# A change to a kernel

A Trainium2 kernel in raw Bass. Each change is traced through the code before it is run; then its result is given, and at the end why.

## The inputs

From the reference program:

~~~python
kernel_name = 'mk_vit_tower_d1_tok_img768_r4_f8819a'
~~~

The reference program's inputs, by name, type and shape:

~~~text
x: float32 [64, 3, 224, 224]
L0_tok_W: float32 [192, 768]
L0_tok_b: float32 [192]
L0_attn_W_attn: float32 [576, 192]
L0_attn_W_out: float32 [192, 192]
L0_attn_lambda_q1: float32 [8]
L0_attn_lambda_k1: float32 [8]
L0_attn_lambda_q2: float32 [8]
L0_attn_lambda_k2: float32 [8]
L0_ffn_gate_w: float32 [192, 4]
L0_ffn_gate_b: float32 [4]
L0_ffn_gate_center: float32 [4]
L0_ffn_w1: float32 [4, 192, 768]
L0_ffn_b1: float32 [4, 768]
L0_ffn_w2: float32 [4, 768, 192]
L0_ffn_b2: float32 [4, 192]
~~~

## The kernel

This version passes the check below. Parts that the changes do not touch are left out, as marked.

~~~python
import math
from contextlib import ExitStack
import concourse.bass as bass
from concourse import mybir
from concourse.alu_op_type import AluOpType as ALU
F32 = mybir.dt.float32
BF16 = mybir.dt.bfloat16
I32 = mybir.dt.int32
ACT = mybir.ActivationFunctionType
AX = mybir.AxisListType
IMAGES, CHANNELS, PIXELS, PATCH = 64, 3, 224, 16
SIDE = PIXELS // PATCH
TOK = SIDE * SIDE
N = IMAGES * TOK
IN = CHANNELS * PATCH * PATCH
D = 192
HEADS, SUBS, HD = 12, 2, 8
DV = SUBS * HD
E, HID = 4, 768
EPS = 1e-5
LAMBDA_INIT = 0.8 - 0.6 * math.exp(-0.3 * 12)
SCALE = 1.0 / math.sqrt(HD)
KD = 96
ND = D // KD
KI = IN // 128
DG = D + E
GT = 7
GTOK = GT * 128
GROUPS = N // GTOK
STEPS = 2 * GT
QKV_HALF = 3 * D // 2
PE_HEADS = 9
TILE = 512
SLOTS = TILE // 128
# ... lines 35 to 39 left out
ALL_ROWS = SPARE_ROW + SPARE * TILE
# ... lines 41 to 43 left out
def wait(engine, sem, value, passed=None):
    if isinstance(value, int):
        if value > 0:
            engine.wait_ge(sem, value)
        return
    engine.wait_ge(sem, value)
    if passed is not None:
        engine.sem_inc(passed, 1)
def prepare(nc, sem, c, a, passed):
    with ExitStack() as ctx:
        def sb(name, shape, dt=F32):
            return ctx.enter_context(nc.sbuf_tensor(name, shape, dt))
        w_nat = sb("w_nat", [KD, ND, IN])
        wo_nat = sb("wo_nat", [KD, ND, D])
        gate = sb("gate", [KD, ND, E])
# ... lines 59 to 67 left out
        gbias = sb("gbias", [128, 2, E])
# ... lines 69 to 76 left out
        with nc.Block() as block:
            @block.sync
            def _(sp):
                sp.dma_start(w_nat[:], a["tok_W"].rearrange("(k p) i -> p k i", k=ND)).then_inc(loaded, 16)
                sp.dma_start(wo_nat[:], a["W_out"].rearrange("(k p) i -> p k i", k=ND)).then_inc(loaded, 16)
                sp.dma_start(gate[:], a["gate_w"].rearrange("(k p) e -> p k e", k=ND)).then_inc(loaded, 16)
                sp.dma_start(bcol[:], a["tok_b_col"]).then_inc(loaded, 16)
                sp.dma_start(c["WT"][:, :, 0:D], a["tok_WT"].rearrange("(k p) h -> p k h", k=KI)).then_inc(loaded, 16)
                sp.dma_start(c["bias"][:, 0:D], a["tok_b"].partition_broadcast(128)).then_inc(loaded, 16)
                sp.dma_start(c["WqkvT"][:], a["W_attnT"].rearrange("(k p) f -> p k f", k=ND)).then_inc(loaded, 16)
                sp.dma_start(c["WoT"][:, :, 0:D], a["W_outT"].rearrange("(k p) f -> p k f", k=ND)).then_inc(loaded, 16)
                for i, name in enumerate(("lambda_q1", "lambda_k1", "lambda_q2", "lambda_k2")):
                    sp.dma_start(lam[:, i, :], a[name].partition_broadcast(128)).then_inc(loaded, 16)
                sp.dma_start(gbias[:, 0, :], a["gate_b"].partition_broadcast(128)).then_inc(loaded, 16)
                sp.dma_start(gbias[:, 1, :], a["gate_center"].partition_broadcast(128)).then_inc(loaded, 16)
# ... lines 92 to 107 left out
            def _(dve):
                nc.vector.memset(mean_w[:], 1.0 / D).then_inc(mean_set, 1)
                dve.wait_ge(loaded, LOADS)
                nc.vector.tensor_copy(brep[:], bcol[:].unsqueeze(2).broadcast_to([KD, ND, 128])).then_inc(rep_set, 1)
                nc.vector.tensor_scalar(wo_nat[:], wo_nat[:], 1.0 - LAMBDA_INIT, None, ALU.mult).then_inc(scaled, 1)
                nc.vector.tensor_scalar(c["WoT"][:, :, 0:D], c["WoT"][:, :, 0:D], 1.0 - LAMBDA_INIT, None,
                                        ALU.mult).then_inc(scaled, 1)
                nc.vector.tensor_tensor(prod[:, 0, :], lam[:, 0, :], lam[:, 1, :], ALU.mult).then_inc(lam_step, 1)
                nc.vector.tensor_tensor(prod[:, 1, :], lam[:, 2, :], lam[:, 3, :], ALU.mult).then_inc(lam_step, 1)
                dve.wait_ge(lam_step, 2)
                nc.vector.reduce_sum(dots[:], prod[:], AX.X).then_inc(lam_step, 1)
                nc.vector.tensor_tensor(c["gbias"][:], gbias[:, 0, :], gbias[:, 1, :], ALU.subtract).then_inc(made, 1)
                dve.wait_ge(means, 1)
                nc.vector.tensor_tensor(gate0[:], gate[:], p_mean[:, 0:E].unsqueeze(1).broadcast_to([KD, ND, E]),
                                        ALU.subtract).then_inc(gate_less, 1)
                dve.wait_ge(lam_exp, 1)
                nc.vector.tensor_tensor(lam_d[:], edots[:, 1:2], edots[:, 0:1], ALU.subtract).then_inc(lam_step, 1)
                dve.wait_ge(lam_step, 4)
                nc.vector.tensor_scalar(c["neg_lambda"][:], lam_d[:], -LAMBDA_INIT, None, ALU.add).then_inc(made, 1)
                dve.wait_ge(folded, 1)
                nc.vector.tensor_copy(c["WT"][:, :, D:DG],
                                      p_fold[:, 0:KI * E].rearrange("p (k e) -> p k e", k=KI)).then_inc(made, 1)
                at = KI * E
                nc.vector.tensor_copy(c["WoT"][:, :, D:DG],
                                      p_fold[0:KD, at:at + ND * E].rearrange("p (k e) -> p k e", k=ND)).then_inc(made, 1)
                at += ND * E
                nc.vector.tensor_copy(c["bias"][:, D:DG], p_fold[:, at:at + E]).then_inc(made, 1)
# ... lines 135 to 139 left out
            def _(pe):
                pe.wait_ge(loaded, LOADS)
                pe.wait_ge(mean_set, 1)
                for k in range(ND):
                    mm = nc.tensor.matmul(p_mean[:, 0:E], mean_w[:], gate[:, k, :], start=k == 0, stop=k == ND - 1)
# ... lines 145 to 148 left out
                jobs = ([(w_nat, i * 128, 128) for i in range(KI)] + [(wo_nat, i * KD, KD) for i in range(ND)]
                        + [(brep, 0, 128)])
                for j, (w, at, m) in enumerate(jobs):
                    for k in range(ND):
                        mm = nc.tensor.matmul(p_fold[0:m, j * E:(j + 1) * E], w[:, k, at:at + m], gate0[:, k, :],
                                              start=k == 0, stop=k == ND - 1)
                mm.then_inc(folded, 1)
def attend(nc, sem, c, a, dram, passed):
    PATCH_AT, STATS_AT = 0, 0
# ... lines 158 to 169 stand in the diff
        def ps(name, shape):
# ... lines 171 to 178 stand in the diff
        xn = [sb(f"xn{i}", [128, D]) for i in range(2)]
        xnT = sb("xnT", [KD, ND, 128])
        qkv = [sb(f"qkv{i}", [128, 2, 3 * D // 2]) for i in range(GT)]
        qk_prod = sb("qk_prod", [128, HEADS * HEADS * DV])
        score = [sb(f"score{i}", [128, HEADS, HEADS, SUBS]) for i in range(2)]
        top_s = [sb(f"top_s{i}", [128, HEADS, SUBS]) for i in range(2)]
        less = [sb(f"less{i}", [128, HEADS, HEADS, SUBS]) for i in range(2)]
# ... lines 186 to 199 stand in the diff
        gate_b = sb("gate_sb", [128, GT, E])
        top = sb("top", [128, GT])
        order = sb("order", [128, 1, E])
        tied = sb("tied", [128, GT, E])
        first = sb("first", [128, GT, E])
        chosen = sb("chosen", [128, GT, E])
        chosen_b = sb("chosen_b", [128, GT, E], BF16)
        place = sb("place", [128, GT, E])
        place_c = sb("place_c", [128, GT, E])
        slot = [sb(f"slot{i}", [128, GT], I32) for i in range(2)]
        number = sb("number_f", [128, GT])
        p_h = ps("p_h", [128, 512])
        p_t = ps("p_t", [KD, ND, 256])
        p_qkv = ps("p_qkv", [128, 2, 512])
        p_y = ps("p_y", [128, 512])
        p_yT = ps("p_yT", [KD, ND, 256])
        p_o = ps("p_o", [128, 512])
# ... lines 217 to 230 stand in the diff
                "eps_h_done", "rstd_h_done", "gate_step", "gate_done", "top_e", "tied_done", "first_done", "chosen_f",
                "chosen_done", "rank_done", "place_done", "base_done", "placed", "slot_done", "number_set",
                "number_next", "constants"))
        class At:
            def __init__(self, i, u, lag):
                self.i, self.u = (i, u - lag) if u >= lag else (i - 1, u - lag + STEPS)
                self.tile = self.i * STEPS + self.u
                self.there = not isinstance(self.i, int) or (self.i >= 0 and self.tile < N // 128)
                self.two = self.u % 2
                self.slot = self.u % GT
                self.half = self.u // GT
                self.group = self.i * 2 + self.half
                self.last = self.slot == GT - 1
        def loop(engine, step):
            for i in range(2):
                for u in range(STEPS):
                    step(i, u)
# ... lines 248 to 255 stand in the diff
                def load(half, row):
                    for k in range(KI):
                        sp.dma_start(x_sb[half][:, k, :], a["xT"][k, :, bass.ds(row, GTOK)]).then_inc(x_loaded[half], 16)
                load(0, 0)
                load(1, GTOK)
                with sp.Fori(0, GROUPS // 2 - 1) as i:
                    row = [sp.snap(i * STEPS * 128 + (2 + n) * GTOK) for n in range(2)]
                    read = [sp.snap(i * STEPS + (1 + n) * GT) for n in range(2)]
                    for n in range(2):
                        wait(sp, patch_done, read[n], passed)
                        load(n, row[n])
            @block.tensor
            def _(pe):
                def step(i, u):
                    t = At(i, u, PATCH_AT)
                    if t.there:
                        if t.slot == 0:
                            pe.wait_ge(x_loaded[t.half], t.i * (16 * KI) + 16 * KI)
                        wait(pe, h0_done, t.tile)
                        for k in range(KI):
                            mm = nc.tensor.matmul(p_h[:, 0:DG], x_sb[t.half][:, k, t.slot * 128:(t.slot + 1) * 128],
                                                  c["WT"][:, k, :], start=k == 0, stop=k == KI - 1)
                        mm.then_inc(patch_done, 1)
                    t = At(i, u, OUT_AT)
                    if t.there:
                        pe.wait_ge(y_copied, t.tile + 1)
                        pe.wait_ge(y_rest, t.tile + 1)
                        wait(pe, yt_copied, t.tile)
                        for k in range(ND):
                            mm = nc.tensor.transpose(p_yT[:, k, 0:128], y[t.two][:, k * KD:(k + 1) * KD], c["ident"][:])
                        mm.then_inc(yt_done, 1)
                    t = At(i, u, NORM_AT)
                    if t.there:
                        pe.wait_ge(xn_done, t.tile + 1)
                        wait(pe, t_copied, t.tile)
                        for k in range(ND):
                            mm = nc.tensor.transpose(p_t[:, k, 0:128], xn[t.two][:, k * KD:(k + 1) * KD], c["ident"][:])
                        mm.then_inc(t_done, 1)
                    t = At(i, u, SUM_AT)
                    if t.there:
                        pe.wait_ge(av_done, t.tile + 1)
                        wait(pe, y_copied, t.tile)
                        for k in range(HEADS):
                            mm = nc.tensor.matmul(p_y[:, 0:PE_HEADS * DV], c["ident"][:], av_prod[t.two][:, 0:PE_HEADS, k, :],
                                                  start=k == 0, stop=k == HEADS - 1)
                        mm.then_inc(sum_done, 1)
                    t = At(i, u, QKV_AT)
                    if t.there:
                        pe.wait_ge(t_copied, t.tile + 1)
                        wait(pe, qkv_copied, t.tile)
# ... lines 306 to 310 left out
                        mm.then_inc(qkv_done, 1)
                    t = At(i, u, OUT_AT)
                    if t.there:
                        pe.wait_ge(yt_copied, t.tile + 1)
                        wait(pe, h1_done, t.tile)
                        for k in range(ND):
                            mm = nc.tensor.matmul(p_o[:, 0:DG], yT[:, k, :], c["WoT"][:, k, :],
                                                  start=k == 0, stop=k == ND - 1)
                        mm.then_inc(out_done, 1)
                    t = At(i, u, GATE_AT)
                    if t.there and t.last:
                        pe.wait_ge(chosen_done, t.group + 1)
                        wait(pe, base_done, t.group)
# ... lines 324 to 328 left out
                        for j in range(GT):
                            mm = nc.tensor.matmul(p_rank[:, GT * E:(GT + 1) * E], c["ones_b"][:], chosen_b[:, j, :],
                                                  start=j == 0, stop=j == GT - 1, skip_group_check=True)
                        mm.then_inc(rank_done, 1)
                loop(pe, step)
            @block.scalar
            def _(act):
                def step(i, u):
                    t = At(i, u, PROB_AT)
# ... lines 338 to 343 stand in the diff
                        wait(act, out_done, t.tile)
                        nc.scalar.copy(yT[:], p_yT[:, :, 0:128]).then_inc(yt_copied, 1)
                    t = At(i, u, NORM_AT)
                    if t.there:
# ... lines 348 to 356 stand in the diff
                        act.wait_ge(qkv_done, t.tile + 1)
                        wait(act, av_done, t.tile - GT + 1)
                        nc.scalar.copy(qkv[t.slot][:], p_qkv[:, :, 0:QKV_HALF]).then_inc(qkv_copied, 1)
                loop(act, step)
# ... lines 361 to 371 stand in the diff
                        q = flat[:, 0:D].rearrange("p (h f) -> p h f", h=HEADS).unsqueeze(2)
                        k = flat[:, D:2 * D].rearrange("p (h f) -> p h f", h=HEADS).unsqueeze(1)
                        dve.wait_ge(qkv_copied, t.tile + 1)
                        wait(dve, score_done, t.tile)
                        nc.vector.tensor_tensor(qk_prod[:].rearrange("p (h k f) -> p h k f", h=HEADS, k=HEADS),
                                                q.broadcast_to([128, HEADS, HEADS, DV]),
                                                k.broadcast_to([128, HEADS, HEADS, DV]), ALU.mult).then_inc(qk_done, 1)
                    t = At(i, u, PROB_AT)
                    if t.there:
# ... lines 381 to 431 stand in the diff
                        wait(dve, yt_done, t.tile - 1)
# ... lines 433 to 453 stand in the diff
                    g = t.group
                    dve.wait_ge(gate_done, g + 1)
                    nc.vector.reduce_max(top[:], gate_b[:], AX.X).then_inc(top_e, 1)
                    dve.wait_ge(top_e, g * 2 + 1)
                    nc.vector.tensor_tensor(tied[:], gate_b[:], top[:].unsqueeze(2).broadcast_to([128, GT, E]),
                                            ALU.is_ge).then_inc(tied_done, 1)
                    dve.wait_ge(tied_done, g + 1)
                    nc.vector.tensor_tensor(first[:], tied[:], order[:].broadcast_to([128, GT, E]),
                                            ALU.mult).then_inc(first_done, 1)
                    dve.wait_ge(first_done, g + 1)
                    nc.vector.reduce_max(top[:], first[:], AX.X).then_inc(top_e, 1)
                    dve.wait_ge(top_e, g * 2 + 2)
                    for out in (chosen, chosen_b):
                        last = nc.vector.tensor_tensor(out[:], first[:], top[:].unsqueeze(2).broadcast_to([128, GT, E]),
                                                       ALU.is_equal)
                    last.then_inc(chosen_done, 1)
                def put(t):
                    g = t.group
                    dve.wait_ge(rank_done, g + 1)
                    nc.vector.tensor_tensor(place[:], p_rank[:, 0:GT * E].rearrange("p (j e) -> p j e", j=GT),
                                            c["next_row"][:].unsqueeze(1).broadcast_to([128, GT, E]),
                                            ALU.add).then_inc(place_done, 1)
                    dve.wait_ge(place_done, g + 1)
                    nc.vector.tensor_tensor(c["next_row"][:], p_rank[:, GT * E:(GT + 1) * E], c["next_row"][:],
                                            ALU.add).then_inc(base_done, 1)
                    nc.vector.tensor_tensor(place_c[:], place[:], chosen[:], ALU.mult).then_inc(placed, 1)
                    dve.wait_ge(placed, g + 1)
                    with nc.allow_low_precision(reason="sums of whole numbers below 2^24"):
                        nc.vector.tensor_reduce(slot[t.half][:], place_c[:], AX.X, ALU.add).then_inc(slot_done, 1)
                dve.wait_ge(constants, 1 + E)
# ... lines 484 to 494 stand in the diff
                        wait(pool, top_done, t.tile + 1, passed)
                        wait(pool, exp_done, t.tile - 1, passed)
# ... lines 497 to 502 stand in the diff
                            wait(pool, number_next, t.group + 1, passed)
                            nc.gpsimd.tensor_copy(rows[t.half][:, :, DG:ROW], number[:].unsqueeze(2)).then_inc(number_set, 1)
                            wait(pool, number_set, t.group + 1, passed)
                            nc.gpsimd.tensor_scalar(number[:], number[:], float(GTOK), None, ALU.add)\
                                .then_inc(number_next, 1)
                            wait(pool, slot_done, t.group + 1, passed)
# ... lines 509 to 546 stand in the diff
                nc.gpsimd.tensor_copy(number[:], c["number"][:]).then_inc(number_next, 1)
                pool.wait_ge(constants, 1 + E)
                loop(pool, step)
                for u in range(STEPS):
                    pool.wait_ge(scattered[u], 16 * (GROUPS // 2))
def experts(nc, sem, c, a, dram, out, passed):
    with ExitStack() as ctx:
        def sb(name, shape, dt=F32):
            return ctx.enter_context(nc.sbuf_tensor("experts_" + name, shape, dt))
        def ps(name, p=128):
            return ctx.enter_context(nc.psum_tensor("experts_" + name, [p, 512], F32))
# ... lines 558 to 568 left out
        before = sb("before_t", [1, TILES])
# ... lines 570 to 576 left out
        w2 = [sb(f"w2_{u}", [128, KH, D]) for u in range(2)]
        b1 = [sb(f"b1_{u}", [128, KH]) for u in range(2)]
        b2 = [sb(f"b2_{u}", [128, D]) for u in range(2)]
        h1b2 = [sb(f"h1b2_{u}", [128, SLOTS, D]) for u in range(2)]
        token = [sb(f"token{u}", [128, SLOTS], I32) for u in range(2)]
        stats = sb("stats_e", [128, SLOTS, 6])
        mv = sb("mv_e", [128, SLOTS, 2])
        veps = sb("veps_e", [128, SLOTS])
        rstd = sb("rstd_e", [128, SLOTS])
        neg_half = sb("neg_half_e", [128, 1])
        xn = [sb(f"xn_e{u}", [128, SLOTS, D]) for u in range(2)]
# ... lines 588 to 591 left out
        p_h = [ps(f"p_he{i}") for i in range(4)]
# ... lines 593 to 599 left out
        (pad_set, iota_set, table_step, table_done, padded, stats_done, mv_done, eps_done, rstd_done, xn_done, t_done,
         t_copied, up_done, gelu_done, down_done, y_done, h1b2_done, token_done, half_set) = (sem("e_" + n) for n in names)
# ... lines 602 to 614 left out
        with nc.Block() as block:
            @block.sync
            def _(sp):
# ... lines 618 to 633 left out
                for e in range(E):
                    row = sp.value_load(fill_i[0:1, e:e + 1], min_val=0, max_val=ALL_ROWS - TILE)
# ... lines 636 to 640 left out
                with sp.Fori(0, TILES // 2 - 1) as i:
                    for u in range(2):
                        row, expert = tile_of(i * 2 + (2 + u))
                        downs = sp.snap(i * (2 * SLOTS) + (1 + u) * SLOTS)
                        tokens = sp.snap(i * 2 + (1 + u))
                        wait(sp, down_done, downs, passed)
                        wait(sp, token_done, tokens, passed)
                        load(u, row, expert)
            @block.gpsimd
            def _(pool):
                nc.gpsimd.memset(pad[:, :, 0:DG], 0.0)
                nc.gpsimd.memset(neg_half[:], -0.5)
                nc.gpsimd.memset(pad[:, :, DG:ROW], float(NO_TOKEN)).then_inc(pad_set, 1)
# ... lines 654 to 660 left out
                def normal(j, u):
                    wait(pool, mv_done, SLOTS * (j + 1), passed)
                    wait(pool, xn_done, SLOTS * j, passed)
                    nc.gpsimd.tensor_scalar(veps[:], mv[:, :, 1], EPS, None, ALU.add).then_inc(eps_done, 1)
                    wait(pool, eps_done, j + 1, passed)
                    nc.gpsimd.tensor_tensor(rstd[:], veps[:], neg_half[:].broadcast_to([128, SLOTS]),
                                            ALU.pow).then_inc(rstd_done, 1)
                    pool.wait_ge(w_loaded[u], round_of(j, u, WL))
                    if not (isinstance(j, int) and j < 2):
                        wait(pool, written[u], (j - u) * (8 * SLOTS), passed)
                    nc.gpsimd.tensor_tensor(h1b2[u][:], x_in[u][:, :, 0:D],
                                            b2[u][:].unsqueeze(1).broadcast_to([128, SLOTS, D]),
                                            ALU.add).then_inc(h1b2_done, 1)
                    nc.gpsimd.tensor_copy(token[u][:], x_in[u][:, :, DG]).then_inc(token_done, 1)
                def step(j, u):
                    if later(j):
                        normal(j + 1, 1 - u)
                    wait(pool, token_done, j + 1, passed)
                    for i in range(SLOTS):
                        wait(pool, y_done, SLOTS * j + i + 1, passed)
                        nc.gpsimd.indirect_dma_start(out, bass.IndirectOffsetOnAxis(ap=token[u][:, i:i + 1], axis=0),
                                                     y_out[u][:, i, :], None, bounds_check=N - 1,
                                                     oob_is_err=False).then_inc(written[u], 16)
# ... lines 684 to 688 left out
            def _(dve):
# ... lines 690 to 695 left out
                rows = c["next_row"][0:1, :]
                nc.vector.tensor_copy(fill_i[:], rows).then_inc(table_done, 1)
# ... lines 698 to 711 left out
                nc.vector.scalar_tensor_tensor(out=row_i[:], in0=offset[:], scalar=float(TILE), in1=first_row[:],
                                               op0=ALU.mult, op1=ALU.add).then_inc(table_done, 1)
                nc.vector.tensor_scalar(expert_i[:], which[:], float(E - 1), None, ALU.min).then_inc(table_done, 1)
                def normal(j, u):
                    wait(dve, x_loaded[u], round_of(j, u, XL))
                    for i in range(SLOTS):
                        nc.vector.bn_stats(stats[:, i, :], x_in[u][:, i, 0:D]).then_inc(stats_done, 1)
                    wait(dve, eps_done, j)
                    wait(dve, stats_done, SLOTS * (j + 1), passed)
                    for i in range(SLOTS):
                        nc.vector.bn_aggr(mv[:, i, :], stats[:, i, :]).then_inc(mv_done, 1)
                    dve.wait_ge(rstd_done, j + 1)
                    for i in range(SLOTS):
                        nc.vector.tensor_scalar(xn[u][:, i, :], x_in[u][:, i, 0:D], mv[:, i, 0:1], rstd[:, i:i + 1],
                                                ALU.subtract, ALU.mult).then_inc(xn_done, 1)
                def step(j, u):
                    if later(j):
                        normal(j + 1, 1 - u)
                    dve.wait_ge(h1b2_done, j + 1)
                    if not (isinstance(j, int) and j < 2):
                        dve.wait_ge(written[u], (j - u) * (8 * SLOTS))
                    for i in range(SLOTS):
                        dve.wait_ge(down_done, SLOTS * j + i + 1)
                        nc.vector.tensor_tensor(y_out[u][:, i, :], p_o[i % 2][:, 0:D], h1b2[u][:, i, :],
                                                ALU.add).then_inc(y_done, 1)
# ... lines 737 to 739 left out
            def _(act):
                def copy_t(j, u):
                    for k in range(ND):
                        act.wait_ge(t_done, ND * j + k + 1)
                        nc.scalar.copy(xnT[u][:, k, :], p_t[k][:]).then_inc(t_copied, 1)
                def step(j, u):
                    for m in range(KH):
                        act.wait_ge(up_done, KH * j + m + 1)
                        if m == 0:
                            act.wait_ge(w_loaded[u], round_of(j, u, WL))
                        nc.scalar.activation(hT[:, m, :], p_h[(KH * u + m) % 4][:], ACT.Gelu,
                                             bias=b1[u][:, m:m + 1]).then_inc(gelu_done, 1)
                    if later(j):
                        copy_t(j + 1, 1 - u)
# ... lines 754 to 756 left out
            def _(pe):
# ... lines 758 to 765 left out
                def step(j, u):
                    pe.wait_ge(w_loaded[u], round_of(j, u, WL))
                    pe.wait_ge(t_copied, ND * (j + 1))
                    for m in range(KH):
                        wait(pe, gelu_done, KH * j + m - 3)
                        for k in range(ND):
                            mm = nc.tensor.matmul(p_h[(KH * u + m) % 4][:], w1[u][:, k, m * 128:(m + 1) * 128],
                                                  xnT[u][:, k, :], start=k == 0, stop=k == ND - 1)
                        mm.then_inc(up_done, 1)
                    if later(j):
                        transposes(j + 1, 1 - u)
                    pe.wait_ge(gelu_done, KH * (j + 1))
                    for i in range(SLOTS):
                        wait(pe, y_done, SLOTS * j + i - 1)
                        for k in range(KH):
                            mm = nc.tensor.matmul(p_o[i % 2][:, 0:D], hT[:, k, i * 128:(i + 1) * 128], w2[u][:, k, :],
                                                  start=k == 0, stop=k == KH - 1)
                        mm.then_inc(down_done, 1)
                transposes(0, 0)
                loop(pe, step)
def build(nc, a, out):
    dram = {"rows": nc.dram_tensor("rows", [ALL_ROWS, ROW], F32, kind="Internal").ap()}
    with ExitStack() as ctx:
        def sb(name, shape, dt=F32):
            return ctx.enter_context(nc.sbuf_tensor(name, shape, dt))
        def in_phase(stack):
            return lambda name: stack.enter_context(nc.semaphore(name))
        c = {
            "ident": sb("ident", [128, 128]),
            "before": sb("before", [128, 128], BF16),
# ... lines 796 to 799 left out
            "bias": sb("bias", [128, DG]),
            "WqkvT": sb("WqkvT", [KD, ND, 3 * D]),
            "WoT": sb("WoT", [KD, ND, DG]),
            "neg_lambda": sb("neg_lambda", [128, 1]),
            "gbias": sb("gbias_c", [128, E]),
        }
        passed = ctx.enter_context(nc.semaphore("passed"))
# ... lines 807 to 838 left out
~~~

## The check

Each version is built for the chip and then run in the instruction-level simulator with its race detector on. The run must end, and the outputs must be finite and agree with the reference within bounds. A version can fail by a data race, a semaphore race, a deadlock, NaN or inf, wrong values, a read of memory that it has not written, or a refusal by the build. The simulator fills memory that was never written with NaN and refuses most reads of bytes that still belong to an earlier tile.

## Change 1, to the kernel above

~~~diff
--- before.py
+++ after.py
@@ -158,12 +158,12 @@
     NORM_AT, QKV_AT = 1, 1
     SCORE_AT = 2
     PROB_AT = 3
-    SUM_AT = 4
-    OUT_AT = 5
-    H1_AT = 6
-    GATE_AT = 7
-    PLACE_AT = 8
-    SCATTER_AT = 14
+    AV_AT = 4
+    SUM_AT = 5
+    OUT_AT = 6
+    H1_AT = 7
+    GATE_AT = 8
+    SCATTER_AT = 15
     with ExitStack() as ctx:
         def sb(name, shape, dt=F32):
             return ctx.enter_context(nc.sbuf_tensor("at_" + name, shape, dt))
@@ -171,8 +171,10 @@
             return ctx.enter_context(nc.psum_tensor("at_" + name, shape, F32))
         x_sb = [sb(f"x_sb{i}", [128, KI, GTOK]) for i in range(2)]
         h0_sb = [sb(f"h0_sb{i}", [128, DG]) for i in range(GT)]
-        stats = [sb(f"stats{i}", [128, 6]) for i in range(2)]
-        mv = [sb(f"mv{i}", [128, 2]) for i in range(2)]
+        neg_mean = [sb(f"neg_mean{i}", [128, 1]) for i in range(2)]
+        squares = [sb(f"squares{i}", [128, 1]) for i in range(2)]
+        shift = [sb(f"shift{i}", [128, 1]) for i in range(2)]
+        unread = [sb(f"unread{i}", [128, D]) for i in range(4)]
         veps = sb("veps", [128, 1])
         rstd = [sb(f"rstd{i}", [128, 1]) for i in range(2)]
         neg_half = sb("neg_half", [128, 1])
@@ -186,14 +188,14 @@
         expo = [sb(f"expo{i}", [128, HEADS, HEADS, SUBS]) for i in range(2)]
         den = sb("den", [128, HEADS, SUBS])
         inv = sb("inv", [128, HEADS, SUBS])
-        prob = sb("prob", [128, HEADS, HEADS, SUBS])
+        prob = [sb(f"prob{i}", [128, HEADS, HEADS, SUBS]) for i in range(2)]
         weight = sb("weight", [128, HEADS, HEADS])
         av_prod = [sb(f"av_prod{i}", [128, HEADS, HEADS, DV]) for i in range(2)]
         y = [sb(f"y{i}", [128, D]) for i in range(2)]
         yT = sb("yT", [KD, ND, 128])
         rows = [sb(f"rows{i}", [128, GT, ROW]) for i in range(2)]
-        stats_h = [sb(f"stats_h{i}", [128, 6]) for i in range(2)]
-        mv_h = [sb(f"mv_h{i}", [128, GT, 2]) for i in range(2)]
+        neg_mean_h = sb("neg_mean_h", [128, 1])
+        squares_h = [sb(f"squares_h{i}", [128, GT]) for i in range(2)]
         veps_h = sb("veps_h", [128, GT])
         rstd_h = sb("rstd_h", [128, GT])
         gate = sb("gate_s", [128, GT, E])
@@ -217,14 +219,14 @@
         p_rank = ps("p_rank", [128, 512])
         x_loaded = [sem(f"x_loaded{i}") for i in range(2)]
         scattered = [sem(f"scattered{i}") for i in range(STEPS)]
-        (patch_done, h0_done, stats_done, mv_done, eps_done, rstd_done, xn_done, t_done, t_copied, qkv_done, qkv_copied,
+        (patch_done, h0_done, mean_done, squares_done, eps_done, rstd_done, shift_done, xn_done, t_done, t_copied, qkv_done, qkv_copied,
          qk_done, score_done, top_done, less_done, exp_done, den_done, inv_done, neg_done, prob_done, weight_done,
-         av_done, sum_done, y_copied, y_rest, yt_done, yt_copied, out_done, h1_done, stats_h_done, mv_h_done) = (
+         av_done, sum_done, y_copied, y_rest, yt_done, yt_copied, out_done, h1_done, mean_h_done, squares_h_done) = (
             sem(n) for n in (
-                "patch_done", "h0_done", "stats_done", "mv_done", "eps_done", "rstd_done", "xn_done", "t_done", "t_copied",
+                "patch_done", "h0_done", "mean_done", "squares_done", "eps_done", "rstd_done", "shift_done", "xn_done", "t_done", "t_copied",
                 "qkv_done", "qkv_copied", "qk_done", "score_done", "top_done", "less_done", "exp_done", "den_done",
                 "inv_done", "neg_done", "prob_done", "weight_done", "av_done", "sum_done", "y_copied", "y_rest",
-                "yt_done", "yt_copied", "out_done", "h1_done", "stats_h_done", "mv_h_done"))
+                "yt_done", "yt_copied", "out_done", "h1_done", "mean_h_done", "squares_h_done"))
         (eps_h_done, rstd_h_done, gate_step, gate_done, top_e, tied_done, first_done, chosen_f, chosen_done, rank_done,
          place_done, base_done, placed, slot_done, number_set, number_next, constants) = (
             sem(n) for n in (
@@ -248,8 +250,8 @@
             with engine.Fori(2, GROUPS // 2) as i:
                 for u in range(STEPS):
                     step(i, u)
-            for u in range(STEPS):
-                step(GROUPS // 2, u)
+            for t in range(SCATTER_AT):
+                step(GROUPS // 2 + t // STEPS, t % STEPS)
         with nc.Block() as block:
             @block.sync
             def _(sp):
@@ -338,6 +340,12 @@
                     if t.there:
                         act.wait_ge(less_done, t.tile + 1)
                         nc.scalar.activation(expo[t.two][:], less[t.two][:], ACT.Exp, scale=SCALE).then_inc(exp_done, 1)
+                    t = At(i, u, NORM_AT)
+                    if t.there:
+                        act.wait_ge(shift_done, t.tile + 1)
+                        wait(act, t_done, t.tile - 1)
+                        nc.scalar.activation(xn[t.two][:], h0_sb[t.slot][:, 0:D], ACT.Identity, bias=shift[t.two][:],
+                                             scale=rstd[t.two][:]).then_inc(xn_done, 1)
                     t = At(i, u, OUT_AT)
                     if t.there:
                         act.wait_ge(yt_done, t.tile + 1)
@@ -348,9 +356,34 @@
                         act.wait_ge(t_done, t.tile + 1)
                         wait(act, qkv_done, t.tile)
                         nc.scalar.copy(xnT[:], p_t[:, :, 0:128]).then_inc(t_copied, 1)
+                    t = At(i, u, H1_AT)
+                    if t.there:
+                        row = rows[t.half][:, t.slot, 0:D]
+                        act.wait_ge(h1_done, t.tile + 1)
+                        wait(act, squares_h_done, t.tile)
+                        nc.scalar.activation(unread[0][:], row, ACT.Copy, scale=-1.0 / D, accum_out=neg_mean_h[:])\
+                            .then_inc(mean_h_done, 1)
+                    t = At(i, u, PATCH_AT)
+                    if t.there:
+                        act.wait_ge(h0_done, t.tile + 1)
+                        nc.scalar.activation(unread[1][:], h0_sb[t.slot][:, 0:D], ACT.Copy, scale=-1.0 / D,
+                                             accum_out=neg_mean[t.two][:]).then_inc(mean_done, 1)
+                    t = At(i, u, H1_AT)
+                    if t.there:
+                        if t.slot == 0:
+                            wait(act, eps_h_done, t.group - 1)
+                        act.wait_ge(mean_h_done, t.tile + 1)
+                        nc.scalar.activation(unread[2][:], row, ACT.Square, bias=neg_mean_h[:],
+                                             accum_out=squares_h[t.half][:, t.slot:t.slot + 1]).then_inc(squares_h_done, 1)
+                    t = At(i, u, PATCH_AT)
+                    if t.there:
+                        act.wait_ge(mean_done, t.tile + 1)
+                        nc.scalar.activation(unread[3][:], h0_sb[t.slot][:, 0:D], ACT.Square, bias=neg_mean[t.two][:],
+                                             accum_out=squares[t.two][:]).then_inc(squares_done, 1)
                     t = At(i, u, SUM_AT)
                     if t.there:
                         act.wait_ge(sum_done, t.tile + 1)
+                        wait(act, yt_done, t.tile - 1)
                         nc.scalar.copy(y[t.two][:, 0:PE_HEADS * DV], p_y[:, 0:PE_HEADS * DV]).then_inc(y_copied, 1)
                     t = At(i, u, QKV_AT)
                     if t.there:
@@ -361,11 +394,6 @@
             @block.vector
             def _(dve):
                 def step(i, u):
-                    t = At(i, u, NORM_AT)
-                    if t.there:
-                        dve.wait_ge(rstd_done, t.tile + 1)
-                        nc.vector.tensor_scalar(xn[t.two][:], h0_sb[t.slot][:, 0:D], mv[t.two][:, 0:1], rstd[t.two][:],
-                                                ALU.subtract, ALU.mult).then_inc(xn_done, 1)
                     t = At(i, u, SCORE_AT)
                     if t.there:
                         flat = qkv[t.slot][:].rearrange("p n f -> p (n f)")
@@ -381,51 +409,28 @@
                         dve.wait_ge(exp_done, t.tile + 1)
                         nc.vector.reduce_sum(den[:], expo[t.two][:].rearrange("p h k s -> p h s k"), AX.X)\
                             .then_inc(den_done, 1)
-                    t = At(i, u, STATS_AT)
-                    if t.there:
-                        dve.wait_ge(patch_done, t.tile + 1)
-                        nc.vector.tensor_tensor(h0_sb[t.slot][:], p_h[:, 0:DG], c["bias"][:], ALU.add).then_inc(h0_done, 1)
-                    t = At(i, u, PROB_AT)
-                    if t.there:
-                        dve.wait_ge(den_done, t.tile + 1)
-                        wait(dve, prob_done, t.tile)
-                        nc.vector.reciprocal(inv[:], den[:]).then_inc(inv_done, 1)
-                    t = At(i, u, STATS_AT)
-                    if t.there:
-                        dve.wait_ge(h0_done, t.tile + 1)
-                        nc.vector.bn_stats(stats[t.two][:], h0_sb[t.slot][:, 0:D]).then_inc(stats_done, 1)
-                    t = At(i, u, PROB_AT)
-                    if t.there:
-                        dve.wait_ge(inv_done, t.tile + 1)
-                        nc.vector.tensor_scalar(inv[:, :, 1], inv[:, :, 1], c["neg_lambda"][:], None,
-                                                ALU.mult).then_inc(neg_done, 1)
-                    t = At(i, u, STATS_AT)
-                    if t.there:
-                        wait(dve, stats_done, t.tile + 1, passed)
-                        nc.vector.bn_aggr(mv[t.two][:], stats[t.two][:]).then_inc(mv_done, 1)
-                    t = At(i, u, PROB_AT)
-                    if t.there:
-                        dve.wait_ge(neg_done, t.tile + 1)
-                        wait(dve, weight_done, t.tile)
-                        nc.vector.tensor_tensor(prob[:], expo[t.two][:],
-                                                inv[:].unsqueeze(2).broadcast_to([128, HEADS, HEADS, SUBS]),
-                                                ALU.mult).then_inc(prob_done, 1)
                     t = At(i, u, H1_AT)
                     if t.there:
                         dve.wait_ge(out_done, t.tile + 1)
                         wait(dve, scattered[t.u], t.i * 16)
                         nc.vector.tensor_tensor(rows[t.half][:, t.slot, 0:DG], p_o[:, 0:DG], h0_sb[t.slot][:],
                                                 ALU.add).then_inc(h1_done, 1)
-                    t = At(i, u, SCORE_AT)
-                    if t.there:
-                        dve.wait_ge(qk_done, t.tile + 1)
-                        wait(dve, less_done, t.tile - 1)
-                        nc.vector.reduce_sum(score[t.two][:].rearrange("p h k s -> p (h k s)"),
-                                             qk_prod[:].rearrange("p (x d) -> p x d", d=HD), AX.X).then_inc(score_done, 1)
-                    t = At(i, u, H1_AT)
-                    if t.there:
-                        dve.wait_ge(h1_done, t.tile + 1)
-                        nc.vector.bn_stats(stats_h[t.two][:], rows[t.half][:, t.slot, 0:D]).then_inc(stats_h_done, 1)
+                    t = At(i, u, PROB_AT)
+                    if t.there:
+                        dve.wait_ge(den_done, t.tile + 1)
+                        wait(dve, prob_done, t.tile)
+                        nc.vector.reciprocal(inv[:], den[:]).then_inc(inv_done, 1)
+                    t = At(i, u, PATCH_AT)
+                    if t.there:
+                        dve.wait_ge(patch_done, t.tile + 1)
+                        wait(dve, h1_done, t.tile - GT + 1)
+                        wait(dve, xn_done, t.tile - GT + 1)
+                        nc.vector.tensor_tensor(h0_sb[t.slot][:], p_h[:, 0:DG], c["bias"][:], ALU.add).then_inc(h0_done, 1)
+                    t = At(i, u, PROB_AT)
+                    if t.there:
+                        dve.wait_ge(inv_done, t.tile + 1)
+                        nc.vector.tensor_scalar(inv[:, :, 1], inv[:, :, 1], c["neg_lambda"][:], None,
+                                                ALU.mult).then_inc(neg_done, 1)
                     t = At(i, u, SUM_AT)
                     if t.there:
                         dve.wait_ge(av_done, t.tile + 1)
@@ -433,21 +438,28 @@
                         nc.vector.reduce_sum(y[t.two][:, PE_HEADS * DV:D].rearrange("p (h d) -> p h d", d=DV),
                                              av_prod[t.two][:, PE_HEADS:HEADS, :, :].rearrange("p h k d -> p h d k"),
                                              AX.X).then_inc(y_rest, 1)
+                    t = At(i, u, PROB_AT)
+                    if t.there:
+                        dve.wait_ge(neg_done, t.tile + 1)
+                        wait(dve, weight_done, t.tile - 1)
+                        nc.vector.tensor_tensor(prob[t.two][:], expo[t.two][:],
+                                                inv[:].unsqueeze(2).broadcast_to([128, HEADS, HEADS, SUBS]),
+                                                ALU.mult).then_inc(prob_done, 1)
+                    t = At(i, u, SCORE_AT)
+                    if t.there:
+                        dve.wait_ge(qk_done, t.tile + 1)
+                        wait(dve, less_done, t.tile - 1)
+                        nc.vector.reduce_sum(score[t.two][:].rearrange("p h k s -> p (h k s)"),
+                                             qk_prod[:].rearrange("p (x d) -> p x d", d=HD), AX.X).then_inc(score_done, 1)
+                    t = At(i, u, GATE_AT)
+                    if t.there and t.last:
+                        choose(t)
                     t = At(i, u, SCORE_AT)
                     if t.there:
                         dve.wait_ge(score_done, t.tile + 1)
                         nc.vector.reduce_max(top_s[t.two][:], score[t.two][:].rearrange("p h k s -> p h s k"), AX.X)\
                             .then_inc(top_done, 1)
-                    t = At(i, u, H1_AT)
-                    if t.there:
-                        if t.slot == 0:
-                            wait(dve, eps_h_done, t.group)
-                        wait(dve, stats_h_done, t.tile + 1, passed)
-                        nc.vector.bn_aggr(mv_h[t.half][:, t.slot, :], stats_h[t.two][:]).then_inc(mv_h_done, 1)
                     t = At(i, u, GATE_AT)
-                    if t.there and t.last:
-                        choose(t)
-                    t = At(i, u, PLACE_AT)
                     if t.there and t.last:
                         put(t)
                 def choose(t):
@@ -484,11 +496,11 @@
                 loop(dve, step)
             @block.gpsimd
             def _(pool):
-                def inverse_std(var, eps_out, out, eps_sem, out_sem, count):
-                    nc.gpsimd.tensor_scalar(eps_out, var, EPS, None, ALU.add).then_inc(eps_sem, 1)
+                def inverse_std(squares, eps_out, out, eps_sem, out_sem, count):
+                    nc.gpsimd.tensor_scalar(eps_out, squares, 1.0 / D, EPS, ALU.mult, ALU.add).then_inc(eps_sem, 1)
                     wait(pool, eps_sem, count, passed)
-                    shape = list(var.shape)
-                    nc.gpsimd.tensor_tensor(out, eps_out, neg_half[:].broadcast_to(shape), ALU.pow).then_inc(out_sem, 1)
+                    nc.gpsimd.tensor_tensor(out, eps_out, neg_half[:].broadcast_to(list(eps_out.shape)),
+                                            ALU.pow).then_inc(out_sem, 1)
                 def step(i, u):
                     t = At(i, u, PROB_AT)
                     if t.there:
@@ -497,6 +509,41 @@
                         nc.gpsimd.tensor_tensor(less[t.two][:], score[t.two][:],
                                                 top_s[t.two][:].unsqueeze(2).broadcast_to([128, HEADS, HEADS, SUBS]),
                                                 ALU.subtract).then_inc(less_done, 1)
+                    t = At(i, u, GATE_AT)
+                    if t.there and t.last:
+                        g = t.group
+                        wait(pool, squares_h_done, t.tile + 1, passed)
+                        inverse_std(squares_h[t.half][:], veps_h[:], rstd_h[:], eps_h_done, rstd_h_done, g + 1)
+                        wait(pool, rstd_h_done, g + 1, passed)
+                        nc.gpsimd.tensor_tensor(gate[:], rows[t.half][:, :, D:DG],
+                                                rstd_h[:].unsqueeze(2).broadcast_to([128, GT, E]),
+                                                ALU.mult).then_inc(gate_step, 1)
+                        wait(pool, gate_step, g + 1, passed)
+                        wait(pool, chosen_done, g, passed)
+                        nc.gpsimd.tensor_tensor(gate_b[:], gate[:], c["gbias"][:].unsqueeze(1).broadcast_to([128, GT, E]),
+                                                ALU.add).then_inc(gate_done, 1)
+                    t = At(i, u, AV_AT)
+                    if t.there:
+                        wait(pool, prob_done, t.tile + 1, passed)
+                        wait(pool, av_done, t.tile, passed)
+                        nc.gpsimd.tensor_tensor(weight[:], prob[t.two][:, :, :, 0], prob[t.two][:, :, :, 1], ALU.add)\
+                            .then_inc(weight_done, 1)
+                        wait(pool, weight_done, t.tile + 1, passed)
+                        wait(pool, sum_done, t.tile - 1, passed)
+                        wait(pool, y_rest, t.tile - 1, passed)
+                        v = qkv[t.slot][:].rearrange("p n f -> p (n f)")[:, 2 * D:3 * D]
+                        nc.gpsimd.tensor_tensor(av_prod[t.two][:],
+                                                weight[:].unsqueeze(3).broadcast_to([128, HEADS, HEADS, DV]),
+                                                v.rearrange("p (k d) -> p k d", k=HEADS).unsqueeze(1)
+                                                .broadcast_to([128, HEADS, HEADS, DV]), ALU.mult).then_inc(av_done, 1)
+                    t = At(i, u, PATCH_AT)
+                    if t.there:
+                        wait(pool, squares_done, t.tile + 1, passed)
+                        wait(pool, xn_done, t.tile - 1, passed)
+                        inverse_std(squares[t.two][:], veps[:], rstd[t.two][:], eps_done, rstd_done, t.tile + 1)
+                        wait(pool, rstd_done, t.tile + 1, passed)
+                        nc.gpsimd.tensor_tensor(shift[t.two][:], neg_mean[t.two][:], rstd[t.two][:],
+                                                ALU.mult).then_inc(shift_done, 1)
                     t = At(i, u, SCATTER_AT)
                     if t.there:
                         if t.slot == 0:
@@ -509,38 +556,6 @@
                         nc.gpsimd.indirect_dma_start(dram["rows"][0:ALL_ROWS, :],
                                                      bass.IndirectOffsetOnAxis(ap=slot[t.half][:, t.slot:t.slot + 1], axis=0),
                                                      rows[t.half][:, t.slot, :], None).then_inc(scattered[t.u], 16)
-                    t = At(i, u, GATE_AT)
-                    if t.there and t.last:
-                        g = t.group
-                        wait(pool, mv_h_done, t.tile + 1, passed)
-                        inverse_std(mv_h[t.half][:, :, 1], veps_h[:], rstd_h[:], eps_h_done, rstd_h_done, g + 1)
-                        wait(pool, rstd_h_done, g + 1, passed)
-                        nc.gpsimd.tensor_tensor(gate[:], rows[t.half][:, :, D:DG],
-                                                rstd_h[:].unsqueeze(2).broadcast_to([128, GT, E]),
-                                                ALU.mult).then_inc(gate_step, 1)
-                        wait(pool, gate_step, g + 1, passed)
-                        wait(pool, chosen_done, g, passed)
-                        nc.gpsimd.tensor_tensor(gate_b[:], gate[:], c["gbias"][:].unsqueeze(1).broadcast_to([128, GT, E]),
-                                                ALU.add).then_inc(gate_done, 1)
-                    t = At(i, u, PROB_AT)
-                    if t.there:
-                        wait(pool, prob_done, t.tile + 1, passed)
-                        wait(pool, av_done, t.tile, passed)
-                        nc.gpsimd.tensor_tensor(weight[:], prob[:, :, :, 0], prob[:, :, :, 1], ALU.add)\
-                            .then_inc(weight_done, 1)
-                        wait(pool, weight_done, t.tile + 1, passed)
-                        wait(pool, sum_done, t.tile - 1, passed)
-                        wait(pool, y_rest, t.tile - 1, passed)
-                        v = qkv[t.slot][:].rearrange("p n f -> p (n f)")[:, 2 * D:3 * D]
-                        nc.gpsimd.tensor_tensor(av_prod[t.two][:],
-                                                weight[:].unsqueeze(3).broadcast_to([128, HEADS, HEADS, DV]),
-                                                v.rearrange("p (k d) -> p k d", k=HEADS).unsqueeze(1)
-                                                .broadcast_to([128, HEADS, HEADS, DV]), ALU.mult).then_inc(av_done, 1)
-                    t = At(i, u, STATS_AT)
-                    if t.there:
-                        wait(pool, mv_done, t.tile + 1, passed)
-                        wait(pool, xn_done, t.tile - 1, passed)
-                        inverse_std(mv[t.two][:, 1:2], veps[:], rstd[t.two][:], eps_done, rstd_done, t.tile + 1)
                 nc.gpsimd.memset(neg_half[:], -0.5).then_inc(constants, 1)
                 for e in range(E):
                     nc.gpsimd.memset(order[:, :, e:e + 1], float(E - e)).then_inc(constants, 1)
~~~

### Trace

1. The diff, hunk by hunk.
 - Lags: AV_AT=4 is new, SUM 5, OUT 6, H1 7, GATE 8; PLACE_AT is removed; SCATTER_AT goes from 14 to 15.
 - Buffers: `stats`/`mv` become `neg_mean`, `squares`, `shift`, `unread[4]`. `prob` becomes two buffers. `stats_h`/`mv_h` become `neg_mean_h` and `squares_h[2]`.
 - Semaphores: mean_done, squares_done, shift_done, mean_h_done and squares_h_done replace the stats/mv ones.
 - `loop`: the tail runs SCATTER_AT=15 steps instead of 14.
 - ScalarE: gains xn, row sums and squares, and a yt_done wait before the `y` copy.
 - VectorE: loses xn and bn_*; h0 gains h1_done and xn_done waits; blocks are reordered; `put` moves to GATE_AT.
 - GpSimd: inverse_std takes squares and scales by 1/D; the gate and AV blocks move before the scatter; `shift` is added.

2. Sizes. TOK=196, N=12544, so there are 98 tiles, STEPS=14, GROUPS=14. The loop runs i=0,1 in Python, Fori over 2..6, then the tail with i=7 (u=0..13) and i=8 (u=0). The last scatter, tile 97 at global step 97+15=112, is i=8, u=0, so 15 tail steps are the right count.

3. New operands. A ScalarE activation takes scale and bias as [128,1] pointers and can give an accumulator output. Identity for xn gives rstd*h0 + shift with shift = -mean*rstd, which is correct. Copy with scale -1/D accumulates -mean. Square with bias -mean accumulates the squared deviations, and the 1/D factor in `inverse_std` turns them into a variance. GpSimd touches only SBUF here. The math closes on `nc.gpsimd.tensor_scalar(eps_out, squares, 1.0 / D, EPS, ALU.mult, ALU.add)`.

4. Is h0_sb reused safely? The write of tile 7 into slot 0 waits h1_done >= 1 and xn_done >= 1. H1 of tile 0 is the residual reader, and xn of tile 0 comes after mean and squares of tile 0 through shift_done. At tile 7, step 7, VectorE has already issued H1 for tile 0 in that same step, so the wait is met.

5. Statistics pairs. `neg_mean[two]` for tile s is written after ScalarE waited shift_done >= s in the NORM block, so the shift reader of tile s-2 is finished. `squares[two]` is covered by the same wait. `shift[two]` and `rstd[two]` are rewritten after `wait(pool, xn_done, t.tile - 1, passed)`, which means xn of tile s-2 is done. `neg_mean_h` is single, and its rewrite waits squares_h_done >= tile. `squares_h[half]` for group g waits eps_h_done >= g-1, which covers group g-2.

6. `prob[two]`: tile t waits weight_done >= t-1, so tile t-2 has been read. `inv` waits prob_done >= t before the reciprocal. `y`: both writers wait yt_done >= t-1, so the transpose of tile t-2 is past. `row` in ScalarE's second H1 block is the Python name bound in the first, with the same `t.there`.

7. Does a step deadlock? At step 14, ScalarE needs shift_done for tile 13 (GpSimd, previous step) and h1_done for tile 7. VectorE's H1 needs out_done for tile 7 (TensorE, step 13). GpSimd's PATCH block needs squares_done for tile 14, which ScalarE gives after h0_done from VectorE, and that comes ahead of `choose` and `put`. For `last` at step 14 (tile 6), `gate` needs squares_h_done >= 7 from step 13; `choose` follows gate_done; TensorE's rank follows chosen_done; `put` follows rank_done. No cycle appears in the printed lines.

8. Now the index class with lag 15. `At` computes `(i, u - lag) if u >= lag else (i - 1, u - lag + STEPS)`. STEPS is 14, so a lag of 15 exceeds one round. Every u takes the second arm with self.u = u-1. For u=1..13 this gives 0..12. For u=0 it gives -1. What does -1 do in each field?
 - two = 1, slot = -1 % 7 = 6, half = -1 // 7 = -1, last = True.
 - Python list indexing turns rows[-1], slot[-1] and scattered[-1] into rows[1], slot[1] and scattered[13].
 - tile = self.i*14 - 1 and group = self.i*2 - 1.
 For i=2: self.i=1, tile 13, group 1, rows[1] slot 6. This is right for global step 28 = 13+15. For i=8: tile 97, group 13, also right. The negative index wraps correctly in the middle and at the end.

9. The first rounds. i=0, u=0 gives self.i=-1, so `there` is False. i=1, u=0 gives self.i=0 and tile=-1. The test is `self.i >= 0 and self.tile < N // 128`: 0 >= 0 is true, and -1 < 98 is true. So `there` is True for a tile that does not exist. Does an inner guard stop it? The only one is `if t.slot == 0:`, and slot is 6, so the block holding the slot_done wait is skipped. The next line issues `indirect_dma_start(dram["rows"][0:ALL_ROWS, :], ... ap=slot[-1][:, 6:7] ..., rows[-1][:, 6, :])`.

10. What do those bytes hold at global step 14? `slot[1]` is first written by `put` of group 1, whose last tile 13 reaches GATE at step 21. `rows[1][:, 6, 0:DG]` is first written by H1 of tile 13 at step 20, and its number column by GpSimd at the scatter of tile 7, step 22. Can GpSimd be so late that those writes have happened? No. GpSimd issues this DMA in its own order before its step-15 work, and step 20's H1 depends on av_done for tile 13, which GpSimd produces at step 17. So on every schedule both the offsets and the data are never-written memory. Junk int32 offsets could also fall outside the table.

11. Later effects. scattered[13] gets an extra 16, so `wait(dve, scattered[t.u], t.i * 16)` for u=13 is met one round early, and tile 13's H1 (i=0) does not wait for the stray read at all. These are possible races on later accesses, while the stray read comes first. Extra SBUF, about 3 KiB of `unread` plus 1152 bytes of `prob`, replaces little and matters little.

12. Weighing. The pipeline rewrite holds in the places traced. The certain fault is the phantom tile -1 at i=1, u=0, from a lag larger than STEPS against an existence test that never checks tile >= 0. It is met at GpSimd's step 14, before any racing write. The forecast is a read of never-written offsets and rows, with races only behind it.

Verdict before the run: it reads memory that it has not written, or goes out of bounds (chance of passing: 4 in 100).

### Result

The version read memory that it had not written, or went out of bounds.

~~~text
RuntimeError: Attempt to read data for sbuf tensor at_slot1 (id: 101) accessed memory that's uninitialized
~~~

## Trying a fix

Steps 8 to 10 found this fault. `SCATTER_AT` of 15 exceeds `STEPS` of 14, so `At` gives `u` -1 and tile -1 at i=1, u=0. The scatter then reads `slot[-1]`, the `at_slot1` of the message, before `put` writes it. `At` must borrow two rounds there.

~~~diff
--- before.py
+++ after.py
@@ -236,5 +236,6 @@
         class At:
             def __init__(self, i, u, lag):
-                self.i, self.u = (i, u - lag) if u >= lag else (i - 1, u - lag + STEPS)
+                back = (lag - u + STEPS - 1) // STEPS if u < lag else 0
+                self.i, self.u = i - back if back else i, u - lag + back * STEPS
                 self.tile = self.i * STEPS + self.u
                 self.there = not isinstance(self.i, int) or (self.i >= 0 and self.tile < N // 128)
~~~

At u=0 with lag 15 `back` is 2 and `self.u` 13: i=1 gives round -1, which `there` rejects, i=2 gives tile 13, and i=8 gives tile 97. Each `scattered[u]` then receives seven increments, as the closing waits ask. Smaller lags map as before. The remaining risk is a race or value fault in the large rewrite that the early stop hid, although the printed waits appear to cover every reused buffer. Chance of passing: 85 in 100.

The patched version passed the check.

The pass confirms the cause, and the patch cures the fault: tile -1 is no longer issued, while every real tile keeps its step. It adds no wait and gives up neither an overlap nor a part of the change; the patched version was not run on a chip. A test `self.tile >= 0` in `self.there` would be another place to mend it, since the real tiles with `u` -1 already came out right.

## Why change 1 failed

The rule comes from the code: an index split that wraps once keeps `self.u` from going negative only for lags up to `STEPS`, and its existence test checks the lower end by the round alone, and the tile only against the upper end. Before the change the largest lag was 14, so the smallest `self.u` was 0 and a round of at least 0 implied a tile of at least 0. A chip would be harmed as well (not run). Leftover int32 offsets would steer writes of rows. The Trainium skill, in "Debugging Trainium Hangs", names an invalid address as a likely cause of an aborted DMA.

The trace in hindsight. The forecast before the first run was right, and step 9 decided it. Step 10 overreached with "on every schedule both the offsets and the data are never-written": only the issue of the DMA is ordered before the AV work of step 17, and nothing orders its read of the row data before the H1 write at step 20. Step 12 overreaches in the same way with "before any racing write", as far as the row data goes. The second fault, the extra 16 on `scattered[13]` in step 11, came from the same phantom DMA, and the patched version does not have it. That version also settles the deadlock question of step 7 for the simulator.

To carry over. When a pipeline lag grows past the number of steps per round, evaluate the index split at the smallest u of the first rounds, and check that the existence test rejects a negative tile before Python's negative list indices hide it.
